# Tail of a gated FFN kernel in raw Bass: the last batch block runs as one whole unit, with the previous block's down projection deferred, a second quantised buffer and rounding shared between engines

A Trainium2 kernel in raw Bass, reviewed for correctness before it was run.

## The reference

~~~python
import numpy as np
import jax
import jax.numpy as jnp
def _softmax(x, axis=-1):
    return jax.nn.softmax(x, axis=axis)
def _gelu(x):
    return jax.nn.gelu(x, approximate=True)
def _silu(x):
    return jax.nn.silu(x)
def _sigmoid(x):
    return jax.nn.sigmoid(x)
def _layernorm(x, axis=-1, eps=1e-05):
    m = jnp.mean(x, axis=axis, keepdims=True)
    v = jnp.var(x, axis=axis, keepdims=True)
    return (x - m) / jnp.sqrt(v + eps)
def _scatter_add(tgt, idx, src, axis=0):
    return tgt.at[idx].add(src)
def _segment_sum(src, seg, n):
    return jax.ops.segment_sum(src, seg, n)
kernel_name = 'mk_cond_seq_d1_seqx_r2_18eb6f'
def setup_inputs(seed: int=0):
    np.random.seed(seed)
    _w = jnp.asarray
    def _rec_inputs():
        import jax
        import jax.numpy as jnp
        _rk = jax.random.key(seed)
        x = -0.0003929 + 0.9999 * jax.random.normal(jax.random.fold_in(_rk, 1), (8, 512, 512), jnp.float32)
        _lenS = 512 - jax.random.randint(jax.random.fold_in(_rk, 7), (8,), 0, max(1, 512 // 4) + 1, jnp.int32)
        _lenS2 = 512 - jax.random.randint(jax.random.fold_in(_rk, 8), (8,), 0, max(1, 512 // 4) + 1, jnp.int32)
        cond_256 = -0.0209273 + 1.04763 * jax.random.normal(jax.random.fold_in(_rk, 11), (8, 128), jnp.float32)
        return (x, cond_256)
    x, cond_256 = _rec_inputs()
    def _L0_cond_setup():
        import jax, jax.numpy as jnp
        import numpy as np
        EPS = 1e-06
        def act_quant(x):
            scale = 127.0 / jnp.clip(jnp.max(jnp.abs(x), axis=-1, keepdims=True), 1e-05, None)
            return jnp.clip(jnp.round(x * scale), -128.0, 127.0) / scale
        def weight_quant(w):
            scale = 1.0 / jnp.clip(jnp.mean(jnp.abs(w)), 1e-05, None)
            return jnp.clip(jnp.round(w * scale), -1.0, 1.0) / scale
        key = jax.random.key(seed)
        k0, k1, k2, k3, k4 = jax.random.split(key, 5)
        B, S, D, FF, C = (4, 2048, 512, 2048, 128)
        return {'x': jax.random.normal(k0, (B, S, D), jnp.float32), 'cond': jax.random.normal(k1, (B, C), jnp.float32), 'norm_w': jax.random.normal(k2, (D, C), jnp.float32) * 0.02, 'up_w': jax.random.normal(k3, (2 * FF, D), jnp.float32) * 0.02, 'down_w': jax.random.normal(k4, (D, FF), jnp.float32) * 0.02}
    _L0_cond_all = _L0_cond_setup()
    _L0_cond_in = {k: v for k, v in _L0_cond_all.items() if k in ('norm_w', 'up_w', 'down_w')}
    del _L0_cond_all
    return {'x': x, 'cond_256': cond_256, 'L0_cond_norm_w': _L0_cond_in['norm_w'], 'L0_cond_up_w': _L0_cond_in['up_w'], 'L0_cond_down_w': _L0_cond_in['down_w']}
def reference(x, cond_256, L0_cond_norm_w, L0_cond_up_w, L0_cond_down_w):
    import jax
    import jax.numpy as jnp
    def _L0_cond_ref(x, cond, norm_w, up_w, down_w):
        import jax, jax.numpy as jnp
        import numpy as np
        EPS = 1e-06
        def act_quant(x):
            scale = 127.0 / jnp.clip(jnp.max(jnp.abs(x), axis=-1, keepdims=True), 1e-05, None)
            return jnp.clip(jnp.round(x * scale), -128.0, 127.0) / scale
        def weight_quant(w):
            scale = 1.0 / jnp.clip(jnp.mean(jnp.abs(w)), 1e-05, None)
            return jnp.clip(jnp.round(w * scale), -1.0, 1.0) / scale
        scale = cond @ norm_w.T + 1.0
        ms = jnp.mean(x * x, axis=-1, keepdims=True)
        h = x * (scale[:, None, :] * jax.lax.rsqrt(ms + EPS))
        u = h @ up_w.T
        val, gate = jnp.split(u, 2, axis=-1)
        h = val * jax.nn.gelu(gate, approximate=False)
        hq = h + jax.lax.stop_gradient(act_quant(h) - h)
        wq = down_w + jax.lax.stop_gradient(weight_quant(down_w) - down_w)
        y = hq @ wq.T
        return y + x
    x = _L0_cond_ref(x, cond_256, L0_cond_norm_w, L0_cond_up_w, L0_cond_down_w)
    return x
_drawn_inputs = setup_inputs
def setup_inputs(seed=0):
    import zlib
    import numpy as np
    out = dict(_drawn_inputs(seed))
    spreads = {}
    factors = {}
    for name, (base, spread) in spreads.items():
        noise = np.random.default_rng([zlib.crc32(name.encode()), seed]).standard_normal(out[name].shape)
        drawn = base * np.exp(spread * noise) if base else spread * noise
        out[name] = jnp.asarray(drawn.astype(out[name].dtype))
    for name, factor in factors.items():
        out[name] = (out[name] * factor).astype(out[name].dtype)
    return out
~~~

## The kernel before

This version passed the check below.

~~~python
import concourse.bass as bass
from concourse import mybir
from contextlib import ExitStack
def gated_ffn_program(nc, x, cond, norm_w, up_w, down_w, out):
    F32, F16, I32 = mybir.dt.float32, mybir.dt.float16, mybir.dt.int32
    ALU, ACT, AX = mybir.AluOpType, mybir.ActivationFunctionType, mybir.AxisListType
    P = nc.NUM_PARTITIONS
    B, T, D = x.shape
    C = cond.shape[1]
    FF = down_w.shape[1]
    KT = D // P
    TT = T // P
    FT = FF // P
    VG = 2
    LAST = B - 1
    MAGIC = 1.5 * 2.0 ** 23
    EXPONENT = 0x7F800000
    TINY = 2.0 ** -100
    W_GAIN = 2.0 ** 13
    H_GAIN = 2.0 ** 9
    RMS_EPS = 1e-6
    QMAX, QMIN, QEPS = 127.0, -128.0, 1e-5
    EARLY = 4
    PAIRS = FT // 2
    QUANT_FROM = 0
    PAIR_ORDER = [(EARLY // 2 + i) % PAIRS for i in range(PAIRS)]
    XPREP_AT = {4 + k: k for k in range(KT)}
    DOWN_AFTER = {9: 0, 11: 1, 13: 2, 14: 3}
    DOWN_AFTER_IN_A = {11: 0, 12: 1, 13: 2, 14: 3}
    DOWN_AFTER_IN_B = {9: 0, 11: 1}
    MAX_GROUPS = [(0, 4), (4, 4), (8, 4), (12, 3), (15, 1)]
    MAX_OPS = 2 * len(MAX_GROUPS) - 1
    MAX_AFTER = {s + n - 1: j for j, (s, n) in enumerate(MAX_GROUPS)}
    WSTAGE = 3
    SQUARES_0 = {1: (0, 1), 2: (2, 3)}
    RMS_0, NORMALISE_0 = 3, 4
    XPREP_AT_0 = {5 + k: k for k in range(KT)}
    DW_LOAD = {k: k for k in range(KT)}
    DW_SUM = {2 + k: k for k in range(KT)}
    DW_TOTAL = 6
    DW_SCALE = {7: 0, 9: 1, 11: 2, 12: 3}
    DW_ROUND = {8: 0, 10: 1, 12: 2, 14: 3}
    DW_T = {9: 0, 11: 1, 13: 2, 15: 3}
    x_v = x.rearrange("b (t p) d -> b p t d", p=P)
    out_v = out.rearrange("b (t p) d -> b p t d", p=P)
    up_v = up_w.rearrange("(v s p) d -> s p v d", v=VG, p=P)
    dw_v = down_w.rearrange("(k p) f -> k p f", p=P)
    ctx = ExitStack()
    with ctx:
        def sb(name, shape, dt):
            return ctx.enter_context(nc.sbuf_tensor(name, shape, dt))
        def pb(name):
            return ctx.enter_context(nc.psum_tensor(name, [P, 512], F32))
        def sem(name):
            return ctx.enter_context(nc.semaphore(name))
        wT = sb("wT", [P, FT, VG, 2 * KT * P], F16)
        dT = sb("dT", [P, FT, D], F16)
        h = sb("h", [P, (FT + EARLY) * T], F32)
        q = sb("q", [P, FT * T], F16)
        xT = sb("xT", [P, 2 * 2 * KT * T], F16)
        xin = sb("xin", [P, TT, D], F32)
        xres = sb("xres", [P, 2, D], F32)
        g = sb("g", [P, 2, T], F32)
        m = sb("m", [P, T], F32)
        mpart = sb("mpart", [P, T], F32)
        junk = sb("junk", [P, FF], F16)
        ident = sb("ident", [P, P], F32)
        ident16 = sb("ident16", [P, P], F16)
        ones = sb("ones", [P, P], F32)
        c_w = sb("c_w", [P, FT * VG], F32)
        inv_w = sb("inv_w", [P, FT * VG], F32)
        c_all = sb("c_all", [P, B * FT * VG], F32)
        c_b = sb("c_b", [P, B], F32)
        inv_b = sb("inv_b", [P, B], F32)
        scl = sb("scl", [P, KT * B], F32)
        bmax = sb("bmax", [P, B], F32)
        brow = sb("brow", [B, 1], F32)
        ss, ms, neg_half, r_pow, r_a, r_b, rstd, amax, amax_inv, qscale, dq = [
            sb(n, [P, TT], F32) for n in
            "ss ms neg_half r_pow r_a r_b rstd amax amax_inv qscale dq".split()]
        dwsum = sb("dwsum", [P, KT], F32)
        dwmean, sw, mdq = [sb(n, [P, 1], F32) for n in ("dwmean", "sw", "mdq")]
        wst = sb("wst", [P, WSTAGE, VG, D], F32)
        whl = sb("whl", [P, 2, VG, 2 * D], F16)
        ystage = whl[:, 0, :, :].rearrange("p v n -> p (v n)").bitcast(F32).rearrange("p (a d) -> p a d", a=2)
        dw2 = sb("dw2", [P, FF], F32)
        q32 = q[:, :].bitcast(F32)
        dw = [q32[:, 0:FF], q32[:, FF:2 * FF], dw2[:, :], h[:, FT * T:(FT + EARLY) * T]]
        ytail = wst[:, :, :, :].rearrange("p a v d -> p (a v) d")[:, 0:TT, :]
        tern = xres[:, :, :].rearrange("p a d -> p (a d)").bitcast(F16)
        nw = h[:, (FT - 1) * T:FT * T].rearrange("p (k c) -> p k c", k=KT)
        nwT = h[:, (FT - 2) * T:(FT - 1) * T].rearrange("p (k c) -> p k c", k=KT)
        cnd = h[0:B, (FT - 3) * T:(FT - 3) * T + C]
        cndT = h[:, (FT - 4) * T:(FT - 4) * T + B]
        class Unit:
            def __init__(self, b, i, t, n):
                self.b, self.i, self.tiles, self.cols = b, i, range(t, t + n), slice(t * P, (t + n) * P)
                self.first = isinstance(i, int) and i == 0
        def whole(b):
            return Unit(b, b, 0, TT)
        def down_after(prev):
            if isinstance(prev.i, int):
                return DOWN_AFTER_IN_B if prev is HALF_A else DOWN_AFTER_IN_A
            return DOWN_AFTER
        HALF_A = Unit(LAST, LAST, 0, TT // 2)
        HALF_B = Unit(LAST, LAST + 1, TT // 2, TT // 2)
        def dw_out(k, half):
            return dT[:, half * PAIRS:(half + 1) * PAIRS, k * P:(k + 1) * P], \
                X[:, :].bitcast(F16).rearrange("p (f d) -> p f d", d=P)
        def h_tiles(u, s, n):
            at = s * T + (u.b % 2 * FT * T if s < EARLY else 0)
            return h[:, bass.ds(at, n * T)].rearrange("p (n t) -> p n t", t=T)[:, :, u.cols]
        def xT_tile(b, part, k, cols=slice(0, T)):
            at = b % 2 * (2 * KT * T) + ((part * KT + k) * T + cols.start)
            return xT[:, bass.ds(at, cols.stop - cols.start)]
        def c_of(b, s, v):
            return c_all[:, bass.ds(b * (FT * VG) + (s * VG + v), 1)]
        def scl_of(b, k):
            return scl[:, bass.ds(b + k * B, 1)]
        def x_block(ap, b):
            return ap[b] if isinstance(b, int) else ap[bass.ds(b, 1)].rearrange("o p t d -> p (o t) d")
        def x_tile(ap, b, t):
            return ap[b, :, t, :] if isinstance(b, int) else ap[bass.ds(b, 1), :, t, :].rearrange("o p d -> p (o d)")
        V = [pb("V0"), pb("V1")]
        G = [pb("G0"), pb("G1")]
        X = pb("X")
        S = pb("S")
        Y = [pb("Y0"), pb("Y1")]
        WB = [S, Y[0], Y[1]]
        X0 = [X, V[1], G[1], Y[1]]
        consts_ready = sem("consts_ready")
        ident_steps = sem("ident_steps")
        cond_loaded = sem("cond_loaded")
        norm_w_loaded = sem("norm_w_loaded")
        condT_psum = sem("condT_psum")
        condT_ready = sem("condT_ready")
        scl_psum = sem("scl_psum")
        scl_steps = sem("scl_steps")
        bmaxT_psum = sem("bmaxT_psum")
        bmax_psum = sem("bmax_psum")
        scl_ready = sem("scl_ready")
        x0_loaded = [sem(f"x0_loaded{t}") for t in range(TT)]
        x_loaded = sem("x_loaded")
        squares_ready = sem("squares_ready")
        ms_ready = sem("ms_ready")
        pow_ready = sem("pow_ready")
        newton_steps = sem("newton_steps")
        rstd_ready = sem("rstd_ready")
        xn_ready = sem("xn_ready")
        xT_psum = sem("xT_psum")
        xhi_ready = sem("xhi_ready")
        xlo_ready = sem("xlo_ready")
        w_loaded = [sem(f"w_loaded{i}") for i in range(WSTAGE)]
        w_steps = sem("w_steps")
        w_scale_ready = sem("w_scale_ready")
        whi_ready = sem("whi_ready")
        wlo_ready = sem("wlo_ready")
        wT_psum = sem("wT_psum")
        wT_ready = sem("wT_ready")
        c_ready = sem("c_ready")
        dw_loaded = [sem(f"dw_loaded{i}") for i in range(KT)]
        dw_sums = sem("dw_sums")
        dw_total_psum = sem("dw_total_psum")
        dw_steps = sem("dw_steps")
        dw_scale_ready = sem("dw_scale_ready")
        dw_scaled = sem("dw_scaled")
        dw_clipped = sem("dw_clipped")
        dw_rounded = sem("dw_rounded")
        dT_psum = sem("dT_psum")
        dT_ready = sem("dT_ready")
        gate_ready = sem("gate_ready")
        val_ready = sem("val_ready")
        gelu_done = sem("gelu_done")
        h_ready = sem("h_ready")
        max_ready = sem("max_ready")
        amaxT_psum = sem("amaxT_psum")
        amax_steps = sem("amax_steps")
        qscale_ready = sem("qscale_ready")
        dq_ready = sem("dq_ready")
        qscale_psum = sem("qscale_psum")
        q_scaled = sem("q_scaled")
        q_clipped = sem("q_clipped")
        q_ready = sem("q_ready")
        y_psum = sem("y_psum")
        y_done = sem("y_done")
        xres_loaded = [sem(f"xres_loaded{i}") for i in range(2)]
        ystage_free = [sem(f"ystage_free{i}") for i in range(2)]
        tail_stored = sem("tail_stored")
        block = ctx.enter_context(nc.Block())
        @block.sync
        def _(sp):
            def load_w(p):
                if p >= WSTAGE:
                    sp.wait_ge(wlo_ready, VG * (p - WSTAGE + 1))
                sp.dma_start(wst[:, p % WSTAGE], up_v[p]).then_inc(w_loaded[p % WSTAGE], 16)
            def load_x(b):
                sp.dma_start(xin[:, :, :], x_block(x_v, b)).then_inc(x_loaded, 16)
            def load_xres(b, t):
                sp.dma_start(xres[:, t % 2, :], x_tile(x_v, b, t)).then_inc(xres_loaded[t % 2], 16)
            def results(b):
                load_xres(b, 0)
                load_xres(b, 1)
                for t in range(TT):
                    sp.wait_ge(y_done, TT * b + (t + 1))
                    sp.dma_start(x_tile(out_v, b, t), ystage[:, t % 2, :]).then_inc(ystage_free[t % 2], 16)
                    if t + 2 < TT:
                        load_xres(b, t + 2)
            sp.dma_start(nw, norm_w.rearrange("(k p) c -> p k c", p=P)).then_inc(norm_w_loaded, 16)
            load_w(0)
            for t in range(TT):
                sp.dma_start(xin[:, t, :], x_tile(x_v, 0, t)).then_inc(x0_loaded[t], 16)
            for p in range(1, WSTAGE):
                load_w(p)
            sp.wait_ge(xT_psum, KT)
            load_x(1)
            for s in range(FT):
                if s + WSTAGE < FT:
                    load_w(s + WSTAGE)
                if s in DW_LOAD:
                    k = DW_LOAD[s]
                    sp.dma_start(dw[k], dw_v[k]).then_inc(dw_loaded[k], 16)
            sp.wait_ge(dT_psum, 2 * KT)
            with sp.Fori(1, LAST) as b:
                sp.wait_ge(xT_psum, KT * b + KT)
                load_x(b + 1)
                results(b - 1)
            sp.wait_ge(xT_psum, KT * B)
            load_x(LAST)
            results(LAST - 1)
            for t in range(TT):
                sp.wait_ge(y_done, TT * LAST + t + 1)
                sp.dma_start(out_v[LAST, :, t, :], ytail[:, t, :]).then_inc(tail_stored, 16)
            for i in range(2):
                sp.wait_ge(ystage_free[i], 16 + 16 * LAST * TT // 2)
            sp.wait_ge(tail_stored, 16 * TT)
        @block.gpsimd
        def _(pool):
            pool.memset(ident[:, :], 0.0).then_inc(ident_steps, 1)
            pool.memset(ones[:, :], 1.0)
            pool.memset(neg_half[:, :], -0.5)
            pool.wait_ge(ident_steps, 1)
            pool.affine_select(out=ident[:, :], in_=ident[:, :], compare_op=ALU.not_equal, fill=1.0,
                               base=0, pattern=[[-1, P]], channel_multiplier=1).then_inc(ident_steps, 1)
            pool.wait_ge(ident_steps, 2)
            pool.tensor_copy(ident16[:, :], ident[:, :]).then_inc(consts_ready, 1)
            def rsqrt(b):
                pool.wait_ge(ms_ready, b + 1)
                pool.tensor_tensor(r_pow[:, :], ms[:, :], neg_half[:, :], ALU.pow).then_inc(pow_ready, 1)
            rsqrt(0)
            with pool.Fori(1, B) as b:
                rsqrt(b)
        @block.scalar
        def _(act):
            act.dma_start(cnd, cond).then_inc(cond_loaded, 16)
            act.preload_act_table(ACT.Gelu)
            def squares(b, tiles=range(TT)):
                if isinstance(b, int) and b == 0:
                    pass
                else:
                    act.wait_ge(x_loaded, 16 * b)
                for t in tiles:
                    if isinstance(b, int) and b == 0:
                        act.wait_ge(x0_loaded[t], 16)
                    sq = act.activation(junk[:, t * D:(t + 1) * D], xin[:, t, :], ACT.Square, accum_out=ss[:, t:t + 1])
                if TT - 1 in tiles:
                    sq.then_inc(squares_ready, 1)
            def normalise(b):
                act.wait_ge(rstd_ready, b + 1)
                for t in range(TT):
                    act.activation(xin[:, t, :], xin[:, t, :], ACT.Copy, scale=rstd[:, t:t + 1])\
                       .then_inc(xn_ready, 1)
            def x_high(b, k, bank=X):
                act.wait_ge(xT_psum, KT * b + (k + 1))
                act.activation(xT_tile(b, 0, k), bank[:, :], ACT.Copy, scale=scl_of(b, k)).then_inc(xhi_ready, 1)
            def w_high(p):
                act.wait_ge(w_scale_ready, p + 1)
                if p >= 2:
                    act.wait_ge(wT_psum, VG * (p - 1))
                for v in (1, 0):
                    act.activation(whl[:, p % 2, v, 0:D], wst[:, p % WSTAGE, v, :], ACT.Copy,
                                   scale=inv_w[:, VG * p + v:VG * p + v + 1]).then_inc(whi_ready, 1)
            def w_out(p, v):
                n = VG * p + (1 - v)
                act.wait_ge(wT_psum, n + 1)
                act.activation(wT[:, p, v, :], WB[n % 3][:, :].bitcast(F16), ACT.Copy).then_inc(wT_ready, 1)
            def gelu(u, s):
                act.wait_ge(gate_ready, FT * u.i + (s + 1))
                if not u.first or s >= 2:
                    act.wait_ge(h_ready, FT * u.i + (s - 1))
                act.activation(g[:, s % 2, u.cols], G[s % 2][:, u.cols], ACT.Gelu, scale=c_of(u.b, s, 1))\
                   .then_inc(gelu_done, 1)
            squares(0)
            w_high(0)
            w_out(0, 1)
            act.wait_ge(scl_ready, 1)
            for k in range(KT):
                x_high(0, k, X0[k])
            w_out(0, 0)
            w_high(1)
            for s in range(FT):
                if 0 < s < FT - 2:
                    w_high(s + 2)
                act.wait_ge(c_ready, s + 1)
                gelu(whole(0), s)
                if s + 1 < FT:
                    w_out(s + 1, 1)
                if s == 0:
                    w_high(2)
                if s in SQUARES_0:
                    squares(1, SQUARES_0[s])
                if s in DW_SUM:
                    k = DW_SUM[s]
                    act.wait_ge(dw_loaded[k], 16)
                    if k == 0:
                        act.wait_ge(squares_ready, 2)
                    else:
                        act.wait_ge(dw_sums, k)
                    act.activation(junk[:, :], dw[k], ACT.Abs, accum_out=dwsum[:, k:k + 1]).then_inc(dw_sums, 1)
                if s in DW_SCALE:
                    k = DW_SCALE[s]
                    act.wait_ge(dw_scale_ready, 1)
                    act.activation(dw[k], dw[k], ACT.Copy, scale=sw[:, 0:1]).then_inc(dw_scaled, 1)
                if s + 1 < FT:
                    w_out(s + 1, 0)
                if s in DW_T:
                    n = 2 * DW_T[s] + 2
                    act.wait_ge(dT_psum, n)
                    act.activation(*dw_out(DW_T[s], 1), ACT.Copy).then_inc(dT_ready, 1)
                if s in XPREP_AT_0:
                    x_high(1, XPREP_AT_0[s])
            act.wait_ge(c_ready, FT + 1)
            with act.Fori(1, LAST) as b:
                for s in range(FT):
                    gelu(whole(b), s)
                    if s == 0:
                        squares(b + 1)
                    if s == 3:
                        normalise(b + 1)
                    if s in XPREP_AT:
                        x_high(b + 1, XPREP_AT[s])
            for u in (HALF_A, HALF_B):
                for s in range(FT):
                    gelu(u, s)
        @block.vector
        def _(dve):
            def rms(b):
                dve.wait_ge(squares_ready, b + 1)
                dve.tensor_scalar(ms[:, :], ss[:, :], 1.0 / D, RMS_EPS, ALU.mult, ALU.add).then_inc(ms_ready, 1)
            def refine(b):
                dve.wait_ge(pow_ready, b + 1)
                dve.tensor_tensor(r_a[:, :], r_pow[:, :], r_pow[:, :], ALU.mult).then_inc(newton_steps, 1)
                dve.wait_ge(newton_steps, 3 * b + 1)
                dve.tensor_tensor(r_b[:, :], r_a[:, :], ms[:, :], ALU.mult).then_inc(newton_steps, 1)
                dve.wait_ge(newton_steps, 3 * b + 2)
                dve.tensor_scalar(r_a[:, :], r_b[:, :], -0.5, 1.5, ALU.mult, ALU.add).then_inc(newton_steps, 1)
                dve.wait_ge(newton_steps, 3 * b + 3)
                dve.tensor_tensor(rstd[:, :], r_pow[:, :], r_a[:, :], ALU.mult).then_inc(rstd_ready, 1)
            def normalise(b):
                dve.wait_ge(rstd_ready, b + 1)
                for t in range(TT):
                    dve.tensor_scalar(xin[:, t, :], xin[:, t, :], rstd[:, t:t + 1], None, ALU.mult).then_inc(xn_ready, 1)
            def x_low(b, k, bank=X):
                dve.wait_ge(xhi_ready, KT * b + (k + 1))
                dve.scalar_tensor_tensor(out=xT_tile(b, 1, k), in0=bank[:, :], scalar=scl_of(b, k),
                                         in1=xT_tile(b, 0, k), op0=ALU.mult, op1=ALU.subtract)\
                   .then_inc(xlo_ready, 1)
            def w_scale(p):
                pair = slice(VG * p, VG * p + VG)
                dve.wait_ge(w_loaded[p % WSTAGE], 16 * (p // WSTAGE + 1))
                dve.tensor_reduce(inv_w[:, pair], wst[:, p % WSTAGE, :, :], AX.X, ALU.max,
                                  apply_absolute_value=True).then_inc(w_steps, 1)
                dve.wait_ge(w_steps, 3 * p + 1)
                dve.tensor_scalar(c_w[:, pair], inv_w[:, pair], TINY, 1.0 / W_GAIN, ALU.max, ALU.mult)\
                   .then_inc(w_steps, 1)
                dve.wait_ge(w_steps, 3 * p + 2)
                dve.tensor_scalar(c_w[:, pair].bitcast(I32), c_w[:, pair].bitcast(I32), EXPONENT, None,
                                  ALU.bitwise_and).then_inc(w_steps, 1)
                dve.wait_ge(w_steps, 3 * p + 3)
                dve.reciprocal(inv_w[:, pair], c_w[:, pair]).then_inc(w_scale_ready, 1)
            def w_low(p, parts=(1, 0)):
                for v in parts:
                    dve.wait_ge(whi_ready, VG * p + 2 - v)
                    dve.scalar_tensor_tensor(out=whl[:, p % 2, v, D:2 * D], in0=wst[:, p % WSTAGE, v, :],
                                             scalar=inv_w[:, VG * p + v:VG * p + v + 1],
                                             in1=whl[:, p % 2, v, 0:D], op0=ALU.mult, op1=ALU.subtract)\
                       .then_inc(wlo_ready, 1)
            def c_first(p):
                pair = slice(VG * p, VG * p + VG)
                dve.tensor_scalar(c_all[:, pair], c_w[:, pair], c_b[:, 0:1], None, ALU.mult).then_inc(c_ready, 1)
            def hidden(u, s):
                n = FT * u.i + (s + 1)
                dve.wait_ge(val_ready, n)
                dve.wait_ge(gelu_done, n)
                dve.scalar_tensor_tensor(out=h_tiles(u, s, 1).rearrange("p n t -> p (n t)"), in0=V[s % 2][:, u.cols],
                                         scalar=c_of(u.b, s, 0), in1=g[:, s % 2, u.cols],
                                         op0=ALU.mult, op1=ALU.mult).then_inc(h_ready, 1)
                if s in MAX_AFTER:
                    largest(u, MAX_AFTER[s])
            def largest(u, j):
                s, n = MAX_GROUPS[j]
                into = mpart if j > 0 else m
                dve.wait_ge(h_ready, FT * u.i + (s + n))
                if j == 0 and not u.first:
                    dve.wait_ge(amaxT_psum, u.i)
                    dve.memset(mpart[:, 0:1], 0.0)
                dve.tensor_reduce(into[:, u.cols], h_tiles(u, s, n).rearrange("p n t -> p t n"), AX.X, ALU.max,
                                  apply_absolute_value=True).then_inc(max_ready, 1)
                if j > 0:
                    dve.wait_ge(max_ready, MAX_OPS * u.i + 2 * j)
                    dve.tensor_tensor(m[:, u.cols], m[:, u.cols], mpart[:, u.cols], ALU.max).then_inc(max_ready, 1)
            def quant_scale(u):
                t = slice(u.tiles.start, u.tiles.stop)
                dve.wait_ge(amaxT_psum, u.i + 1)
                dve.tensor_reduce(qscale[:, t], X[:, u.cols].rearrange("p (t f) -> p t f", f=P), AX.X, ALU.max)\
                   .then_inc(amax_steps, 1)
                dve.wait_ge(amax_steps, 3 * u.i + 1)
                dve.tensor_scalar(amax[:, t], qscale[:, t], QEPS, None, ALU.max).then_inc(amax_steps, 1)
                dve.wait_ge(amax_steps, 3 * u.i + 2)
                dve.reciprocal(amax_inv[:, t], amax[:, t]).then_inc(amax_steps, 1)
                dve.wait_ge(amax_steps, 3 * u.i + 3)
                dve.tensor_scalar(qscale[:, t], amax_inv[:, t], QMAX, None, ALU.mult).then_inc(qscale_ready, 1)
                dve.tensor_scalar(dq[:, t], amax[:, t], mdq[:, 0:1], None, ALU.mult).then_inc(dq_ready, 1)
            def q_scale(u, i):
                pair = h_tiles(u, 2 * PAIR_ORDER[i], 2)
                dve.wait_ge(qscale_psum, u.i + 1)
                dve.tensor_tensor(pair, pair, S[:, u.cols].unsqueeze(1).to_broadcast([P, 2, len(u.tiles) * P]),
                                  ALU.mult).then_inc(q_scaled, 1)
            def q_clip(u, i):
                pair = h_tiles(u, 2 * PAIR_ORDER[i], 2)
                dve.wait_ge(q_scaled, PAIRS * u.i + (i + 1))
                dve.tensor_scalar(pair, pair, QMAX, QMIN, ALU.min, ALU.max).then_inc(q_clipped, 1)
            def q_round(u, i):
                s = 2 * PAIR_ORDER[i]
                dve.wait_ge(q_clipped, PAIRS * u.i + (i + 1))
                dve.tensor_scalar(q[:, s * T:(s + 2) * T].rearrange("p (n t) -> p n t", t=T)[:, :, u.cols],
                                  h_tiles(u, s, 2), MAGIC, MAGIC, ALU.add, ALU.subtract).then_inc(q_ready, 1)
            def y_out(u, t, bank, res, stage):
                dve.wait_ge(dq_ready, u.i + 1)
                dve.wait_ge(y_psum, TT * u.b + (t + 1))
                dve.scalar_tensor_tensor(out=stage, in0=bank[:, :], scalar=dq[:, t:t + 1], in1=res,
                                         op0=ALU.mult, op1=ALU.add).then_inc(y_done, 1)
            def behind(prev, s):
                if s < PAIRS:
                    q_scale(prev, s)
                    q_clip(prev, s)
                    q_round(prev, s)
                after = down_after(prev)
                if s - 1 in after:
                    t = after[s - 1]
                    if prev is HALF_A:
                        y_out(prev, t, Y[t % 2], xin[:, t, :], ytail[:, t, :])
                    else:
                        use = 32 * prev.b + 16 * (t // 2 + 1)
                        dve.wait_ge(xres_loaded[t % 2], use)
                        dve.wait_ge(ystage_free[t % 2], use)
                        y_out(prev, t, Y[t % 2], xres[:, t % 2, :], ystage[:, t % 2, :])
            for i in range(2):
                dve.memset(dq[:, i:i + 1], 0.0).then_inc(ystage_free[i], 16)
            dve.wait_ge(condT_psum, 1)
            dve.tensor_copy(nwT, G[0][:, :].rearrange("p (k c) -> p k c", k=KT))
            dve.tensor_copy(cndT, V[0][:, 0:B]).then_inc(condT_ready, 1)
            w_scale(0)
            dve.wait_ge(scl_psum, 1)
            dve.tensor_scalar(scl[:, :], G[1][:, 0:KT * B], 1.0, None, ALU.add).then_inc(scl_steps, 1)
            dve.wait_ge(scl_steps, 1)
            dve.tensor_reduce(bmax[:, :], scl[:, :].rearrange("p (k b) -> p b k", b=B), AX.X, ALU.max,
                              apply_absolute_value=True).then_inc(scl_steps, 1)
            dve.wait_ge(bmaxT_psum, 1)
            dve.tensor_reduce(brow[:, :], V[1][0:B, 0:P], AX.X, ALU.max).then_inc(scl_steps, 1)
            rms(0)
            dve.wait_ge(bmax_psum, 1)
            dve.tensor_scalar(c_b[:, :], V[0][:, 0:B], TINY, 1.0 / H_GAIN, ALU.max, ALU.mult).then_inc(scl_steps, 1)
            dve.wait_ge(scl_steps, 4)
            dve.tensor_scalar(c_b[:, :].bitcast(I32), c_b[:, :].bitcast(I32), EXPONENT, None, ALU.bitwise_and)\
               .then_inc(scl_steps, 1)
            dve.wait_ge(scl_steps, 5)
            dve.reciprocal(inv_b[:, :], c_b[:, :]).then_inc(scl_steps, 1)
            dve.wait_ge(scl_steps, 6)
            dve.tensor_tensor(scl[:, :].rearrange("p (k b) -> p k b", b=B), scl[:, :].rearrange("p (k b) -> p k b", b=B),
                              inv_b[:, :].unsqueeze(1).to_broadcast([P, KT, B]), ALU.mult).then_inc(scl_ready, 1)
            w_low(0, (1,))
            refine(0)
            normalise(0)
            w_low(0, (0,))
            dve.wait_ge(scl_ready, 1)
            c_first(0)
            w_scale(1)
            for k in range(KT):
                x_low(0, k, X0[k])
            w_low(1)
            w_scale(2)
            def down_mean():
                dve.wait_ge(dw_total_psum, 1)
                dve.tensor_reduce(dwmean[:, :], X[:, 0:KT], AX.X, ALU.add).then_inc(dw_steps, 1)
                dve.wait_ge(dw_steps, 1)
                dve.tensor_scalar(dwmean[:, :], dwmean[:, :], 1.0 / (D * FF), QEPS, ALU.mult, ALU.max)\
                   .then_inc(dw_steps, 1)
                dve.wait_ge(dw_steps, 2)
                dve.reciprocal(sw[:, :], dwmean[:, :]).then_inc(dw_scale_ready, 1)
                dve.tensor_scalar(mdq[:, :], dwmean[:, :], 1.0 / QMAX, None, ALU.mult).then_inc(dw_steps, 1)
            def down_round(k):
                dve.wait_ge(dw_scaled, k + 1)
                dve.tensor_scalar(dw[k], dw[k], 1.0, -1.0, ALU.min, ALU.max).then_inc(dw_clipped, 1)
                dve.wait_ge(dw_clipped, k + 1)
                if k > 0:
                    dve.wait_ge(dT_psum, 2 * k)
                dve.tensor_scalar(tern, dw[k], MAGIC, MAGIC, ALU.add, ALU.subtract).then_inc(dw_rounded, 1)
            for s in range(FT):
                if s + 2 < FT:
                    w_low(s + 2)
                if s + 3 < FT:
                    w_scale(s + 3)
                if s + 1 < FT:
                    c_first(s + 1)
                if s == DW_TOTAL:
                    down_mean()
                if s in DW_T:
                    dve.wait_ge(dT_psum, 2 * DW_T[s] + 1)
                    dve.tensor_copy(*dw_out(DW_T[s], 0)).then_inc(dT_ready, 1)
                if s in DW_ROUND:
                    down_round(DW_ROUND[s])
                hidden(whole(0), s)
                if s == RMS_0:
                    rms(1)
                if s == NORMALISE_0:
                    refine(1)
                    normalise(1)
                if s in XPREP_AT_0:
                    x_low(1, XPREP_AT_0[s])
            dve.wait_ge(gelu_done, FT)
            dve.tensor_tensor(c_all[:, :].rearrange("p (b n) -> p b n", b=B),
                              c_w[:, :].unsqueeze(1).to_broadcast([P, B, FT * VG]),
                              c_b[:, :].unsqueeze(2).to_broadcast([P, B, FT * VG]), ALU.mult).then_inc(c_ready, 1)
            dve.wait_ge(c_ready, FT + 1)
            with dve.Fori(1, LAST) as b:
                quant_scale(whole(b - 1))
                for s in range(FT):
                    hidden(whole(b), s)
                    if s == 1:
                        rms(b + 1)
                    if s == 2:
                        refine(b + 1)
                    if s in XPREP_AT:
                        x_low(b + 1, XPREP_AT[s])
                    behind(whole(b - 1), s)
            for prev, u in ((whole(LAST - 1), HALF_A), (HALF_A, HALF_B)):
                quant_scale(prev)
                if prev is HALF_A:
                    dve.wait_ge(x_loaded, 16 * B)
                for s in range(FT):
                    hidden(u, s)
                    behind(prev, s)
            quant_scale(HALF_B)
            for i in range(PAIRS + 1):
                if i < PAIRS:
                    q_scale(HALF_B, i)
                if i > 0:
                    q_round(HALF_B, i - 1)
                if i < PAIRS:
                    q_clip(HALF_B, i)
            for t in HALF_B.tiles:
                y_out(HALF_B, t, V[t % 2], xin[:, t, :], ytail[:, t, :])
        @block.tensor
        def _(pe):
            def transpose_x(b, k, bank=X):
                if k == 0:
                    pe.wait_ge(xn_ready, TT * b + TT)
                if bank is X and not (isinstance(b, int) and b == 0):
                    pe.wait_ge(xlo_ready, KT * b + k)
                for t in range(TT):
                    tr = pe.transpose(bank[:, t * P:(t + 1) * P], xin[:, t, k * P:(k + 1) * P], ident[:, :])
                tr.then_inc(xT_psum, 1)
            def transpose_w(p, v):
                n = VG * p + (1 - v)
                pe.wait_ge(wlo_ready, n + 1)
                if n >= 3:
                    pe.wait_ge(wT_ready, n - 2)
                bank = WB[n % 3][:, :].bitcast(F16)
                for j in range(2 * KT):
                    tr = pe.transpose(bank[:, j * P:(j + 1) * P], whl[:, p % 2, v, j * P:(j + 1) * P], ident16[:, :])
                tr.then_inc(wT_psum, 1)
            def transpose_dw(k, half):
                pe.wait_ge(dw_rounded, k + 1)
                if k == 0 and half == 0:
                    pe.wait_ge(xlo_ready, 2 * KT)
                else:
                    pe.wait_ge(dT_ready, 2 * k + half)
                for j in range(PAIRS):
                    tr = pe.transpose(X[:, :].bitcast(F16)[:, j * P:(j + 1) * P],
                                      tern[:, (half * PAIRS + j) * P:(half * PAIRS + j + 1) * P], ident16[:, :])
                tr.then_inc(dT_psum, 1)
            def up(u, s, v):
                bank, done, free = (G[s % 2], gate_ready, gelu_done) if v else (V[s % 2], val_ready, h_ready)
                if not u.first or s >= 2:
                    pe.wait_ge(free, FT * u.i + (s - 1))
                for k in range(KT):
                    if u.first and s == 0 and v:
                        pe.wait_ge(xlo_ready, k + 1)
                    high = wT[:, s, v, k * P:(k + 1) * P]
                    low = wT[:, s, v, (KT + k) * P:(KT + k + 1) * P]
                    pe.matmul(bank[:, u.cols], high, xT_tile(u.b, 0, k, u.cols), start=(k == 0), stop=False)
                    pe.matmul(bank[:, u.cols], high, xT_tile(u.b, 1, k, u.cols), start=False, stop=False)
                    mm = pe.matmul(bank[:, u.cols], low, xT_tile(u.b, 0, k, u.cols), start=False, stop=(k == KT - 1))
                mm.then_inc(done, 1)
            def transpose_max(u):
                pe.wait_ge(max_ready, MAX_OPS * u.i + MAX_OPS)
                pe.wait_ge(xlo_ready, KT * u.b + KT)
                for t in u.tiles:
                    tr = pe.transpose(X[:, t * P:(t + 1) * P], m[:, t * P:(t + 1) * P], ident[:, :])
                tr.then_inc(amaxT_psum, 1)
            def spread_scale(u):
                pe.wait_ge(qscale_ready, u.i + 1)
                for t in u.tiles:
                    tr = pe.transpose(S[:, t * P:(t + 1) * P], qscale[:, t:t + 1].to_broadcast([P, P]), ident[:, :])
                tr.then_inc(qscale_psum, 1)
            def down(u, t, bank, steps, first, last):
                for s in steps:
                    mm = pe.matmul(bank[:, :], q[:, s * T + t * P:s * T + (t + 1) * P], dT[:, s, :],
                                   start=(s == first), stop=(s == last))
                if last in steps:
                    mm.then_inc(y_psum, 1)
            def behind(prev, s):
                if s == 0:
                    spread_scale(prev)
                after = down_after(prev)
                if s in after:
                    t = after[s]
                    pe.wait_ge(q_ready, PAIRS * prev.i + PAIRS)
                    if t >= 2:
                        pe.wait_ge(y_done, TT * prev.b + (t - 1))
                    down(prev, t, Y[t % 2], range(FT), 0, FT - 1)
            pe.wait_ge(consts_ready, 1)
            pe.wait_ge(norm_w_loaded, 16)
            for k in range(KT):
                pe.transpose(G[0][:, k * P:(k + 1) * P], nw[:, k, :], ident[:, :])
            pe.wait_ge(cond_loaded, 16)
            pe.transpose(V[0][:, 0:B], cnd, ident[0:B, 0:B]).then_inc(condT_psum, 1)
            pe.wait_ge(condT_ready, 1)
            for k in range(KT):
                mm = pe.matmul(G[1][:, k * B:(k + 1) * B], nwT[:, k, :], cndT, start=True, stop=True)
            mm.then_inc(scl_psum, 1)
            pe.wait_ge(scl_steps, 2)
            pe.transpose(V[1][0:B, 0:P], bmax[:, :], ident[:, :]).then_inc(bmaxT_psum, 1)
            pe.wait_ge(scl_steps, 3)
            pe.transpose(V[0][:, 0:B], brow[:, :].to_broadcast([B, P]), ident[0:B, 0:B]).then_inc(bmax_psum, 1)
            transpose_w(0, 1)
            for k in range(KT):
                transpose_x(0, k, X0[k])
            transpose_w(0, 0)
            for s in range(FT):
                for v in (1, 0):
                    pe.wait_ge(wT_ready, VG * s + 2 - v)
                    up(whole(0), s, v)
                    if s + 1 < FT:
                        transpose_w(s + 1, v)
                    if s in DW_T:
                        transpose_dw(DW_T[s], 1 - v)
                    if s == DW_TOTAL and v:
                        pe.wait_ge(dw_sums, KT)
                        pe.wait_ge(xlo_ready, KT + sum(at < s for at in XPREP_AT_0))
                        pe.matmul(X[:, 0:KT], ones[:, :], dwsum[:, :], start=True, stop=True).then_inc(dw_total_psum, 1)
                if s == DW_TOTAL:
                    pe.wait_ge(dw_scale_ready, 1)
                if s in XPREP_AT_0:
                    transpose_x(1, XPREP_AT_0[s])
            pe.wait_ge(wT_ready, VG * FT)
            pe.wait_ge(dT_ready, 2 * KT)
            with pe.Fori(1, LAST) as b:
                pe.wait_ge(xlo_ready, KT * b + KT)
                for s in range(FT):
                    up(whole(b), s, 1)
                    if s == 0:
                        transpose_max(whole(b - 1))
                    up(whole(b), s, 0)
                    if s in XPREP_AT:
                        transpose_x(b + 1, XPREP_AT[s])
                    behind(whole(b - 1), s)
            pe.wait_ge(xlo_ready, KT * B)
            for prev, u in ((whole(LAST - 1), HALF_A), (HALF_A, HALF_B)):
                for s in range(FT):
                    up(u, s, 1)
                    if s == 0:
                        transpose_max(prev)
                    up(u, s, 0)
                    behind(prev, s)
            transpose_max(HALF_B)
            spread_scale(HALF_B)
            for i in range(PAIRS):
                pe.wait_ge(q_ready, PAIRS * HALF_B.i + i + 1)
                s = 2 * PAIR_ORDER[i]
                for t in HALF_B.tiles:
                    down(HALF_B, t, V[t % 2], (s, s + 1), 2 * PAIR_ORDER[0], 2 * PAIR_ORDER[-1] + 1)
_INS = ["x", "cond_256", "L0_cond_norm_w", "L0_cond_up_w", "L0_cond_down_w"]
_OUTS = [((8, 512, 512), "float32")]
def kernel(**inputs):
    import numpy as _np
    import concourse.bacc as _bacc
    from concourse import mybir as _mybir
    from concourse.bass_utils import run_bass_kernel_spmd as _run
    nc = _bacc.Bacc("TRN2", target_bir_lowering=False, num_devices=1)
    arrays, args = {}, []
    for name in _INS:
        a = _np.ascontiguousarray(inputs[name])
        arrays[f"in_{name}_dram"] = a
        args.append(nc.dram_tensor(f"in_{name}_dram", a.shape, _mybir.dt.from_np(a.dtype), kind="ExternalInput").ap())
    for i, (shape, dtype) in enumerate(_OUTS):
        dt = _mybir.dt.from_np(_np.dtype(dtype))
        args.append(nc.dram_tensor(f"out_{i}_dram", shape, dt, kind="ExternalOutput").ap())
    gated_ffn_program(nc, *args)
    r = _run(nc, [arrays], core_ids=[0])
    return r.results[0]["out_0_dram"]
~~~

## The change

The last block used to run as two half-width units; it now runs as one unit, `FINAL`, so that its up projection uses full 512-column matmuls. The down projection of the block before it, `BEFORE`, moves behind those matmuls and fills the tensor engine while `FINAL` is being quantised. `FINAL`'s quantised activations go into the first quarter of the spent `wT` storage, so `q` stays intact for `BEFORE`. The vector engine rounds the even pairs and the scalar engine the odd ones, and four free PSUM banks accumulate the last four output tiles.

~~~diff
--- before.py
+++ after.py
@@ -25,10 +25,10 @@
     QUANT_FROM = 0
     PAIR_ORDER = [(EARLY // 2 + i) % PAIRS for i in range(PAIRS)]
     XPREP_AT = {4 + k: k for k in range(KT)}
     DOWN_AFTER = {9: 0, 11: 1, 13: 2, 14: 3}
-    DOWN_AFTER_IN_A = {11: 0, 12: 1, 13: 2, 14: 3}
-    DOWN_AFTER_IN_B = {9: 0, 11: 1}
+    STAGED_AT = {0: 0, 1: 1, 3: 2, 5: 3}
+    BY_TILE_FROM = 6
     MAX_GROUPS = [(0, 4), (4, 4), (8, 4), (12, 3), (15, 1)]
     MAX_OPS = 2 * len(MAX_GROUPS) - 1
     MAX_AFTER = {s + n - 1: j for j, (s, n) in enumerate(MAX_GROUPS)}
     WSTAGE = 3
@@ -97,20 +97,21 @@
                 self.b, self.i, self.tiles, self.cols = b, i, range(t, t + n), slice(t * P, (t + n) * P)
                 self.first = isinstance(i, int) and i == 0
         def whole(b):
             return Unit(b, b, 0, TT)
-        def down_after(prev):
-            if isinstance(prev.i, int):
-                return DOWN_AFTER_IN_B if prev is HALF_A else DOWN_AFTER_IN_A
-            return DOWN_AFTER
-        HALF_A = Unit(LAST, LAST, 0, TT // 2)
-        HALF_B = Unit(LAST, LAST + 1, TT // 2, TT // 2)
+        FINAL = Unit(LAST, LAST, 0, TT)
+        BEFORE = Unit(LAST - 1, LAST - 1, 0, TT)
+        q_end = wT[:, :, :, :].rearrange("p s v n -> p (s v n)")[:, 0:FT * T]
         def dw_out(k, half):
             return dT[:, half * PAIRS:(half + 1) * PAIRS, k * P:(k + 1) * P], \
                 X[:, :].bitcast(F16).rearrange("p (f d) -> p f d", d=P)
         def h_tiles(u, s, n):
             at = s * T + (u.b % 2 * FT * T if s < EARLY else 0)
             return h[:, bass.ds(at, n * T)].rearrange("p (n t) -> p n t", t=T)[:, :, u.cols]
+        def q_of(u, i):
+            s = 2 * PAIR_ORDER[i]
+            to = q_end if u is FINAL else q[:, :]
+            return to[:, s * T:(s + 2) * T].rearrange("p (n t) -> p n t", t=T)
         def xT_tile(b, part, k, cols=slice(0, T)):
             at = b % 2 * (2 * KT * T) + ((part * KT + k) * T + cols.start)
             return xT[:, bass.ds(at, cols.stop - cols.start)]
         def c_of(b, s, v):
@@ -126,8 +127,9 @@
         X = pb("X")
         S = pb("S")
         Y = [pb("Y0"), pb("Y1")]
         WB = [S, Y[0], Y[1]]
+        LASTY = [V[0], V[1], G[0], G[1]]
         X0 = [X, V[1], G[1], Y[1]]
         consts_ready = sem("consts_ready")
         ident_steps = sem("ident_steps")
         cond_loaded = sem("cond_loaded")
@@ -180,8 +182,10 @@
         qscale_psum = sem("qscale_psum")
         q_scaled = sem("q_scaled")
         q_clipped = sem("q_clipped")
         q_ready = sem("q_ready")
+        magic_added = sem("magic_added")
+        q_ready_act = sem("q_ready_act")
         y_psum = sem("y_psum")
         y_done = sem("y_done")
         xres_loaded = [sem(f"xres_loaded{i}") for i in range(2)]
         ystage_free = [sem(f"ystage_free{i}") for i in range(2)]
@@ -288,8 +292,16 @@
                 if not u.first or s >= 2:
                     act.wait_ge(h_ready, FT * u.i + (s - 1))
                 act.activation(g[:, s % 2, u.cols], G[s % 2][:, u.cols], ACT.Gelu, scale=c_of(u.b, s, 1))\
                    .then_inc(gelu_done, 1)
+            def add_magic(u, i):
+                pair = h_tiles(u, 2 * PAIR_ORDER[i], 2)
+                act.wait_ge(q_clipped, PAIRS * u.i + (i + 1))
+                act.activation(pair, pair, ACT.Copy, bias=MAGIC).then_inc(magic_added, 1)
+            def q_round(u, i):
+                act.wait_ge(magic_added, (i + 1) // 2)
+                act.activation(q_of(u, i), h_tiles(u, 2 * PAIR_ORDER[i], 2), ACT.Copy, bias=-MAGIC)\
+                   .then_inc(q_ready_act, 1)
             squares(0)
             w_high(0)
             w_out(0, 1)
             act.wait_ge(scl_ready, 1)
@@ -337,11 +349,13 @@
                     if s == 3:
                         normalise(b + 1)
                     if s in XPREP_AT:
                         x_high(b + 1, XPREP_AT[s])
-            for u in (HALF_A, HALF_B):
-                for s in range(FT):
-                    gelu(u, s)
+            for s in range(FT):
+                gelu(FINAL, s)
+            for i in range(1, PAIRS, 2):
+                add_magic(FINAL, i)
+                q_round(FINAL, i)
         @block.vector
         def _(dve):
             def rms(b):
                 dve.wait_ge(squares_ready, b + 1)
@@ -429,12 +443,11 @@
                 pair = h_tiles(u, 2 * PAIR_ORDER[i], 2)
                 dve.wait_ge(q_scaled, PAIRS * u.i + (i + 1))
                 dve.tensor_scalar(pair, pair, QMAX, QMIN, ALU.min, ALU.max).then_inc(q_clipped, 1)
             def q_round(u, i):
-                s = 2 * PAIR_ORDER[i]
                 dve.wait_ge(q_clipped, PAIRS * u.i + (i + 1))
-                dve.tensor_scalar(q[:, s * T:(s + 2) * T].rearrange("p (n t) -> p n t", t=T)[:, :, u.cols],
-                                  h_tiles(u, s, 2), MAGIC, MAGIC, ALU.add, ALU.subtract).then_inc(q_ready, 1)
+                dve.tensor_scalar(q_of(u, i), h_tiles(u, 2 * PAIR_ORDER[i], 2), MAGIC, MAGIC, ALU.add, ALU.subtract)\
+                   .then_inc(q_ready, 1)
             def y_out(u, t, bank, res, stage):
                 dve.wait_ge(dq_ready, u.i + 1)
                 dve.wait_ge(y_psum, TT * u.b + (t + 1))
                 dve.scalar_tensor_tensor(out=stage, in0=bank[:, :], scalar=dq[:, t:t + 1], in1=res,
@@ -443,18 +456,15 @@
                 if s < PAIRS:
                     q_scale(prev, s)
                     q_clip(prev, s)
                     q_round(prev, s)
-                after = down_after(prev)
-                if s - 1 in after:
-                    t = after[s - 1]
-                    if prev is HALF_A:
-                        y_out(prev, t, Y[t % 2], xin[:, t, :], ytail[:, t, :])
-                    else:
-                        use = 32 * prev.b + 16 * (t // 2 + 1)
-                        dve.wait_ge(xres_loaded[t % 2], use)
-                        dve.wait_ge(ystage_free[t % 2], use)
-                        y_out(prev, t, Y[t % 2], xres[:, t % 2, :], ystage[:, t % 2, :])
+                if prev is not BEFORE and s - 1 in DOWN_AFTER:
+                    staged_out(prev, DOWN_AFTER[s - 1])
+            def staged_out(u, t):
+                use = 32 * u.b + 16 * (t // 2 + 1)
+                dve.wait_ge(xres_loaded[t % 2], use)
+                dve.wait_ge(ystage_free[t % 2], use)
+                y_out(u, t, Y[t % 2], xres[:, t % 2, :], ystage[:, t % 2, :])
             for i in range(2):
                 dve.memset(dq[:, i:i + 1], 0.0).then_inc(ystage_free[i], 16)
             dve.wait_ge(condT_psum, 1)
             dve.tensor_copy(nwT, G[0][:, :].rearrange("p (k c) -> p k c", k=KT))
@@ -542,25 +552,25 @@
                         refine(b + 1)
                     if s in XPREP_AT:
                         x_low(b + 1, XPREP_AT[s])
                     behind(whole(b - 1), s)
-            for prev, u in ((whole(LAST - 1), HALF_A), (HALF_A, HALF_B)):
-                quant_scale(prev)
-                if prev is HALF_A:
-                    dve.wait_ge(x_loaded, 16 * B)
-                for s in range(FT):
-                    hidden(u, s)
-                    behind(prev, s)
-            quant_scale(HALF_B)
+            quant_scale(BEFORE)
+            for s in range(FT):
+                hidden(FINAL, s)
+                behind(BEFORE, s)
+            quant_scale(FINAL)
             for i in range(PAIRS + 1):
                 if i < PAIRS:
-                    q_scale(HALF_B, i)
-                if i > 0:
-                    q_round(HALF_B, i - 1)
+                    q_scale(FINAL, i)
+                if i in STAGED_AT:
+                    staged_out(BEFORE, STAGED_AT[i])
                 if i < PAIRS:
-                    q_clip(HALF_B, i)
-            for t in HALF_B.tiles:
-                y_out(HALF_B, t, V[t % 2], xin[:, t, :], ytail[:, t, :])
+                    q_clip(FINAL, i)
+                if i > 0 and i % 2:
+                    q_round(FINAL, i - 1)
+            dve.wait_ge(x_loaded, 16 * B)
+            for t in range(TT):
+                y_out(FINAL, t, LASTY[t], xin[:, t, :], ytail[:, t, :])
         @block.tensor
         def _(pe):
             def transpose_x(b, k, bank=X):
                 if k == 0:
@@ -613,23 +623,25 @@
                 for t in u.tiles:
                     tr = pe.transpose(S[:, t * P:(t + 1) * P], qscale[:, t:t + 1].to_broadcast([P, P]), ident[:, :])
                 tr.then_inc(qscale_psum, 1)
             def down(u, t, bank, steps, first, last):
+                of = q_end if u is FINAL else q
                 for s in steps:
-                    mm = pe.matmul(bank[:, :], q[:, s * T + t * P:s * T + (t + 1) * P], dT[:, s, :],
+                    mm = pe.matmul(bank[:, :], of[:, s * T + t * P:s * T + (t + 1) * P], dT[:, s, :],
                                    start=(s == first), stop=(s == last))
                 if last in steps:
                     mm.then_inc(y_psum, 1)
             def behind(prev, s):
                 if s == 0:
                     spread_scale(prev)
-                after = down_after(prev)
-                if s in after:
-                    t = after[s]
-                    pe.wait_ge(q_ready, PAIRS * prev.i + PAIRS)
+                if prev is not BEFORE and s in DOWN_AFTER:
+                    down_tile(prev, DOWN_AFTER[s])
+            def down_tile(u, t, steps=range(FT)):
+                if 0 in steps:
+                    pe.wait_ge(q_ready, PAIRS * u.i + PAIRS)
                     if t >= 2:
-                        pe.wait_ge(y_done, TT * prev.b + (t - 1))
-                    down(prev, t, Y[t % 2], range(FT), 0, FT - 1)
+                        pe.wait_ge(y_done, TT * u.b + (t - 1))
+                down(u, t, Y[t % 2], steps, 0, FT - 1)
             pe.wait_ge(consts_ready, 1)
             pe.wait_ge(norm_w_loaded, 16)
             for k in range(KT):
                 pe.transpose(G[0][:, k * P:(k + 1) * P], nw[:, k, :], ident[:, :])
@@ -675,22 +687,35 @@
                     if s in XPREP_AT:
                         transpose_x(b + 1, XPREP_AT[s])
                     behind(whole(b - 1), s)
             pe.wait_ge(xlo_ready, KT * B)
-            for prev, u in ((whole(LAST - 1), HALF_A), (HALF_A, HALF_B)):
-                for s in range(FT):
-                    up(u, s, 1)
-                    if s == 0:
-                        transpose_max(prev)
-                    up(u, s, 0)
-                    behind(prev, s)
-            transpose_max(HALF_B)
-            spread_scale(HALF_B)
+            for s in range(FT):
+                up(FINAL, s, 1)
+                if s == 0:
+                    transpose_max(BEFORE)
+                up(FINAL, s, 0)
+                behind(BEFORE, s)
+            down_tile(BEFORE, 0)
+            transpose_max(FINAL)
+            down_tile(BEFORE, 1, range(0, FT // 2))
+            spread_scale(FINAL)
+            down_tile(BEFORE, 1, range(FT // 2, FT))
+            down_tile(BEFORE, 2)
+            down_tile(BEFORE, 3)
+            def final_pair(i, t):
+                s = 2 * PAIR_ORDER[i]
+                down(FINAL, t, LASTY[t], (s, s + 1), 2 * PAIR_ORDER[0], 2 * PAIR_ORDER[-1] + 1)
             for i in range(PAIRS):
-                pe.wait_ge(q_ready, PAIRS * HALF_B.i + i + 1)
-                s = 2 * PAIR_ORDER[i]
-                for t in HALF_B.tiles:
-                    down(HALF_B, t, V[t % 2], (s, s + 1), 2 * PAIR_ORDER[0], 2 * PAIR_ORDER[-1] + 1)
+                if i % 2:
+                    pe.wait_ge(q_ready_act, i // 2 + 1)
+                else:
+                    pe.wait_ge(q_ready, PAIRS * LAST + i // 2 + 1)
+                if i < BY_TILE_FROM:
+                    for t in range(TT):
+                        final_pair(i, t)
+            for t in range(TT):
+                for i in range(BY_TILE_FROM, PAIRS):
+                    final_pair(i, t)
 _INS = ["x", "cond_256", "L0_cond_norm_w", "L0_cond_up_w", "L0_cond_down_w"]
 _OUTS = [((8, 512, 512), "float32")]
 def kernel(**inputs):
     import numpy as _np
~~~

## The check

The check is the build for the chip, then a run in the instruction-level simulator with its race detector on. The run must end, and the outputs must be finite and agree with the reference within bounds. The ways it can end:

A. it passes
B. a data race: two accesses to the same memory (SBUF, PSUM or DRAM) that nothing orders, a PSUM bank conflict among them
C. a semaphore race: a wait that different increments can meet, or an increment or clear that is not ordered with a wait and can change what the wait sees
D. deadlock or hang: instructions wait on each other for ever, whether the build finds the cycle, the simulator stops, or the run times out
E. NaN or inf turns up in an output or on the way
F. wrong values: finite, but they differ from the reference by more than the check allows
G. a read of memory that was never written or still holds another tile's data, or an access out of bounds
H. the build refuses the kernel: no space, an operand or instruction that the hardware rules do not allow, or a check of the builder such as low-precision accumulation
I. the chip stops the program with an error

## The review, before the run

Sizes: FT=16, TT=4, PAIRS=8, `PAIR_ORDER`=[2,3,4,5,6,7,0,1]; `BEFORE` has b=i=6 and `FINAL` has b=i=7.

**Least trusted: `dq`, one [P, 4] buffer with two live users.**
- In the loop, `quant_scale(b-1)` writes `dq`, and every `y_out` of that block follows before the next `quant_scale`.
- The new tail runs `quant_scale(BEFORE)`, all sixteen steps without a `y_out`, then `quant_scale(FINAL)`. Only after that does `staged_out(BEFORE, STAGED_AT[i])` run.
- `FINAL.tiles` is 0..3, so `dve.tensor_scalar(dq[:, t], amax[:, t], mdq[:, 0:1], ...)` replaces all four columns before `BEFORE` has used any of them. The old halves wrote disjoint columns and consumed them in turn.
- Block 6 is therefore dequantised with block 7's per-token maxima. The result is finite but wrong.

**Ordering of that access.**
- `y_out(BEFORE, 0)` waits `dq_ready` >= 7, which the previous write already met. The `FINAL` write is increment 8.
- The only DVE instruction between that write and the read is `q_scale(FINAL, 0)`. It waits `qscale_psum` >= 8, which leads back through PE to `qscale_ready`. That increment sits on the instruction before the `dq` write, so it proves nothing about `dq`.
- `q_scaled` is first waited on in `q_clip`, after `staged_out`.
- `xres_loaded[0]` and `ystage_free[0]` >= 208 and `y_psum` >= 25 all come from work independent of this write.
- So a DVE write and a DVE read of the same bytes have no completion wait between them. The Trainium skill's VectorE page says program order on one engine does not make read-after-write safe.
- The kernel already self-waits for such hazards: `newton_steps`, `q_scaled`, and even `squares_ready` before ACT rewrites `junk`. A detector that ties a wait to the increments needed to meet it reports `dq` before any output is compared. For tiles 1 to 3, the `q_scaled` wait orders the access, but the value is still wrong.

**Checked and closed:**
- `q_end` over `wT`: it covers columns 0..8191, steps 0..3. DVE and ACT write it only after `amaxT_psum` >= 8, which PE raises after every `up(FINAL, ...)`.
- `q`: `BEFORE` still reads it, and `q_of` sends only `FINAL` to `q_end`.
- `q_ready`: 56 from blocks 0..6, then 57..60 for pairs 0, 2, 4, 6. PE waits 56 + i//2 + 1.
- `q_ready_act`: 1..4 for pairs 1, 3, 5, 7. `magic_added` is waited at (i+1)//2, also 1..4.
- `q_clipped`: 57..64 for `FINAL`; ACT waits 58, 60, 62, 64.
- `h`: ACT rewrites an odd pair in place only after its clip, and DVE does not touch that pair again.
- `LASTY`: V and G were last read by `hidden` and `gelu` at steps 14 and 15, and `q_ready` >= 57 follows both.
- `down_tile(BEFORE, 1)` split in two: start at s=0, stop and increment at s=15. The transposes between write S, not Y[1].
- Y reuse: tile 2 waits `y_done` >= 25, tile 3 waits 26.
- S: `spread_scale(FINAL)` waits `qscale_ready` >= 8, after all `q_scale(BEFORE)`.
- Deadlock: `staged_out` 0 and 1 need only down tiles 0 and 1, and PE issues `spread_scale(FINAL)` in time. Tiles 2 and 3 then follow.
- `y_psum`: `FINAL` tiles finish in order, 29..32.
- `x_loaded`: eight loads, 128 = `16 * B`.
- Numerics: adding and then subtracting MAGIC on ACT, with an fp32 store between, rounds as DVE's two-op form does.

The overwrite is certain. The open question is whether the race detector or the output comparison reports it first.

Chances: A 3%, B 54%, C 2%, D 2%, E 1%, F 35%, G 1%, H 2%, I 0%.

Forecast: B

## The result

The version failed with a data race.

~~~text
RaceCondition: Single-core race (core 0)
READ(dq) without proper synchronization with prior op WRITE(dq) which is DVE instruction #659, but this READ is only synchronized with DVE instructions through #658.
Prior Instruction I-1788 : DVE TensorScalarPtr out=[dt.float32@dq_set:[[4, 128], [1, 4]]] in=[dt.float32@amax_set:[[4, 128], [1, 4]], dt.float32@mdq_set:[[1, 128], [1, 1]]] op0=AluOpType.mult reverse0=False op1=AluOpType.bypass reverse1=False apply_transpose=False is_tensor_scalar_addr=False is_scalar_tensor_tensor=False is_tensor_tensor_scan=False negate_second_output=False  update:S[dq_ready]++1
Current Instruction I-1795 : DVE TensorScalarPtr wait:S[y_psum]>=25 out=[dt.float32@whl_set:[[2048, 128], [1, 512]]] in=[dt.float32@Y0_set:[[512, 128], [1, 512]], dt.float32@dq_set:[[4, 128], [1, 1]], dt.float32@xres_set:[[1024, 128], [1, 512]]] op0=AluOpType.mult reverse0=False op1=AluOpType.add reverse1=False apply_transpose=False is_tensor_scalar_addr=False is_scalar_tensor_tensor=True is_tensor_tensor_scan=False negate_second_output=False  update:S[y_done]++1
~~~

## The repair

A later version passed the same check. Against the failing version:

~~~diff
--- before.py
+++ after.py
@@ -78,6 +78,7 @@
         ss, ms, neg_half, r_pow, r_a, r_b, rstd, amax, amax_inv, qscale, dq = [
             sb(n, [P, TT], F32) for n in
             "ss ms neg_half r_pow r_a r_b rstd amax amax_inv qscale dq".split()]
+        dq_end = sb("dq_end", [P, TT], F32)
         dwsum = sb("dwsum", [P, KT], F32)
         dwmean, sw, mdq = [sb(n, [P, 1], F32) for n in ("dwmean", "sw", "mdq")]
         wst = sb("wst", [P, WSTAGE, VG, D], F32)
@@ -107,6 +108,8 @@
         def h_tiles(u, s, n):
             at = s * T + (u.b % 2 * FT * T if s < EARLY else 0)
             return h[:, bass.ds(at, n * T)].rearrange("p (n t) -> p n t", t=T)[:, :, u.cols]
+        def dq_of(u):
+            return dq_end if u is FINAL else dq
         def q_of(u, i):
             s = 2 * PAIR_ORDER[i]
             to = q_end if u is FINAL else q[:, :]
@@ -433,7 +436,7 @@
                 dve.reciprocal(amax_inv[:, t], amax[:, t]).then_inc(amax_steps, 1)
                 dve.wait_ge(amax_steps, 3 * u.i + 3)
                 dve.tensor_scalar(qscale[:, t], amax_inv[:, t], QMAX, None, ALU.mult).then_inc(qscale_ready, 1)
-                dve.tensor_scalar(dq[:, t], amax[:, t], mdq[:, 0:1], None, ALU.mult).then_inc(dq_ready, 1)
+                dve.tensor_scalar(dq_of(u)[:, t], amax[:, t], mdq[:, 0:1], None, ALU.mult).then_inc(dq_ready, 1)
             def q_scale(u, i):
                 pair = h_tiles(u, 2 * PAIR_ORDER[i], 2)
                 dve.wait_ge(qscale_psum, u.i + 1)
@@ -450,7 +453,7 @@
             def y_out(u, t, bank, res, stage):
                 dve.wait_ge(dq_ready, u.i + 1)
                 dve.wait_ge(y_psum, TT * u.b + (t + 1))
-                dve.scalar_tensor_tensor(out=stage, in0=bank[:, :], scalar=dq[:, t:t + 1], in1=res,
+                dve.scalar_tensor_tensor(out=stage, in0=bank[:, :], scalar=dq_of(u)[:, t:t + 1], in1=res,
                                          op0=ALU.mult, op1=ALU.add).then_inc(y_done, 1)
             def behind(prev, s):
                 if s < PAIRS:
~~~

## Which parts matter

Each of these was run through the same check:

- only the part of the repair at lines 81 to 81 (from `dwsum = sb("dwsum", [P, KT], F32)`) of the failing version: failed with a data race, as before
- the repair without its part at lines 436 to 436 (from `dve.tensor_scalar(dq[:, t], amax[:, t], mdq[:, 0:1], None, ALU.mult).t`) of the failing version: failed with a data race, as before
- the repair without its part at lines 453 to 453 (from `dve.scalar_tensor_tensor(out=stage, in0=bank[:, :], scalar=dq[:, t:t +`) of the failing version: passed the check

## Why

**The fault.** `dq` is a single `[P, TT]` buffer, and the new tail keeps two blocks' scales live in it.

In the loop, `quant_scale(whole(b - 1))` writes `dq`, and all four `y_out` calls of that block follow before the next `quant_scale`. The change breaks that rhythm. `behind` now skips outputs when `prev is BEFORE`, so DVE runs in this order:

1. `quant_scale(BEFORE)` writes `dq`; `dq_ready` reaches 7.
2. Sixteen steps of `hidden(FINAL, s)` and `behind(BEFORE, s)` run with no `y_out`.
3. `quant_scale(FINAL)` writes all four columns of `dq`; `dq_ready` goes to 8.
4. `q_scale(FINAL, 0)` runs.
5. `staged_out(BEFORE, STAGED_AT[0])` calls `y_out(BEFORE, 0, ...)`, which reads `dq[:, 0:1]`.

**How the message arises.** The read waits `y_psum` >= 4·6 + 1 = 25, the value printed on I-1795; its other operands (`Y0`, `xres`, `whl`) also fit tile 0 of block 6. The prior write I-1788 increments `dq_ready`, and its operands are those of the last line of `quant_scale`.

The read's own wait on `dq_ready` is `u.i + 1` = 7, which step 1 already met. It does not cover step 3. The DVE operation between them waits on `qscale_psum`. PE raises that after `qscale_ready`, which sits on the `qscale` write one line before the `dq` write. This fits "only synchronized with DVE instructions through #658" while the write is #659. The first DVE wait on `q_scaled` for this unit is in `q_clip`, after the read.

**The repair.** `dq_end` and `dq_of` give `FINAL` its own scale buffer.

- The write side (line 436) removes the race. Without it the same kind of failure returns, and allocating `dq_end` alone changes nothing.
- With it, the last write to `dq` is the one that `dq_ready` >= 7 covers, and `y_out(BEFORE, t)` waits for that count.
- The read side (line 453) is not needed to pass: the repair without it passed the check. By the code, that variant dequantises block 7 with block 6's scales, and nothing reads `dq_end`. Line 453 is what makes block 7 correct, and the comparison did not notice its absence.

The full repair is therefore a cure. It separates the two lifetimes, and `y_out(FINAL, t)` waits `dq_ready` >= 8, which covers the `dq_end` write. The write-side part without line 453 satisfies the check but moves the wrong scale from block 6 to block 7.

The rest of the change (`q_end`, the rounding shared with ACT, `LASTY`, the deferred `down_tile` calls) is untouched by the repair and passed with it.

**Not settled.** Adding only a wait on `dq_ready` >= 8 before the read would order the access but leave block 6 with block 7's scales; not run. Whether the failing version's outputs would have exceeded the bounds is also unknown, because the race stopped it first. The mirror error passing suggests they might not have. The bounds are not printed.

## On a chip

Yes: by the code, `dq` is overwritten before any tile of block 6 uses it, so block 6 would be scaled by block 7's maxima, finite and with no error. The stale read that the Trainium skill's VectorE page measures between consecutive operations is less likely here, since that page reports that one intervening DVE operation removed it in its measurement, and `q_scale(FINAL, 0)` stands between. No chip run is shown.

## The review in hindsight

The forecast was right, and the deciding step was precise: `qscale_ready` "sits on the instruction before the `dq` write, so it proves nothing about `dq`", together with `dq_ready` >= 7 being met by the earlier write. The tool's #658 and #659 fit that.

One real flaw is the weight on F. The review treated "The result is finite but wrong" as enough for the comparison to object, and left open only which of the two "reports it first". It never estimated the size of the error. The output is `y + x`, and a wrong `dq` touches only the `y` term, by the ratio of two tokens' maxima. The repair without its read side carries the mirror error in block 7 and passed, so 35% for F was probably too high.

A smaller gap is that the VectorE rule on same-engine read-after-write, right as cited, was given without its other half: the same page says one intervening DVE operation removes the effect. The review itself had counted one such operation, `q_scale(FINAL, 0)`. The detector objects regardless, so the step stands; the omission bears only on what a chip would be likely to show.

## What to carry to other kernels

When a change defers a stage past the next block's setup, list every small per-block buffer the deferred stage still reads, scales as well as data: here `q` got a second buffer and `dq` did not. Check also which write a counted wait names: a threshold met by an earlier increment does not order a later write to the same buffer, and raising the threshold to that later write orders the access but still reads the wrong block's value. Passing a tolerance check does not prove that the right scale was used: the repair without its read side passed although its code gives block 7 the scales of block 6.
